# A change to a kernel

A Trainium2 kernel in raw Bass. Each change is traced through the code before it is run; then its result is given, and at the end why.

## The inputs

The reference program's inputs, by name, type and shape:

~~~text
x: float32 [8, 128, 512]
ctx_4096: float32 [8, 128, 512]
g_xattn: float32 [1]
g_ffn: float32 [1]
L0_xattn_Wq: float32 [1536, 512]
L0_xattn_Wk: float32 [384, 512]
L0_xattn_Wv: float32 [384, 512]
L0_xattn_Wo: float32 [512, 1536]
L0_ffn_gate_qweight: int32 [64, 1376]
L0_ffn_gate_scales: float32 [4, 1376]
L0_ffn_gate_qzeros: int32 [4, 172]
L0_ffn_gate_g_idx: int32 [512]
L0_ffn_up_qweight: int32 [64, 1376]
L0_ffn_up_scales: float32 [4, 1376]
L0_ffn_up_qzeros: int32 [4, 172]
L0_ffn_up_g_idx: int32 [512]
L0_ffn_down_qweight: int32 [172, 512]
L0_ffn_down_scales: float32 [10, 512]
L0_ffn_down_qzeros: int32 [10, 64]
L0_ffn_down_g_idx: int32 [1376]
~~~

## The kernel

This version passes the check below. Parts that the changes do not touch are left out, as marked.

~~~python
from contextlib import ExitStack
import concourse.bass as bass
from concourse import mybir
F32 = mybir.dt.float32
F32R = mybir.dt.float32r
I32 = mybir.dt.int32
ALU = mybir.AluOpType
ACT = mybir.ActivationFunctionType
AX = mybir.AxisListType
P = 128
BATCH, TOK, D = 8, 128, 512
HEADS, KV, HD = 16, 4, 96
GROUP = HEADS // KV
DC = D // P
PAIRS = BATCH // 2
QT = 3
TAIL = 32
INTER = 1376
NT = (INTER + P - 1) // P
LAST_N = INTER - (NT - 1) * P
SCALE = float(HD) ** -0.5
EPS = 1e-5
HIGH, LOW = 0, 1
PASSES = ((HIGH, HIGH), (HIGH, LOW), (LOW, HIGH))
PACK = 8
ZB = 2
# ... lines 27 to 36 stand in the diff
    P1 Q2.2 S3 O1 D1 Y0 R3 L
    P2 Q3.0 Q3.1 S4 O2 D2 Y1 R4 A
    P3 Q3.2 H0 S5 O3 D3 Y2 H1 R5
    P4 H2 H3 S6 O4 D4 Y3 R6
    P5 Q0.0 Q0.1 S7 O5 D5 Y4 R7
    P6 Q0.2 O6 K0 D6 Y5 K1
    K2 P7 O7 Y6 Q1.0 Q1.1 S8 Y7 R8 Q1.2 S9""".split()
LAST_STEPS = """
# ... lines 45 to 50 left out
    P5 S7 O5 D5 Y4 R7 T1 W0
    P6 X0 X1 O6 Y5 X2 T2
    P7 X3 O7 W1 Y6 X4 X5 Y7""".split()
EARLY = 6
W_EARLY = 2
# ... lines 56 to 66 stand in the diff
ATT_SPLIT = PRO_SPLIT + (PAIRS - 1) * PAIR_SPLIT + len(ring_jobs(LAST_STEPS)) - 2 * UNITS
ATT_JOBS = PRO_JOBS + (PAIRS - 1) * PAIR_JOBS + len(ring_jobs(pair_steps(True)))
# ... lines 69 to 88 stand in the diff
def dequant_blocks(i, last):
    out = [("gate", 0, i, P), ("gate", 1, i, P), ("up", 0, i, P), ("up", 1, i, P)]
    for k in range(3):
        if last and 3 * i + k >= NT:
            continue
        rows = LAST_N if last and 3 * i + k == NT - 1 else P
        out.append(("down", 0, i * 3 + k, rows))
    return out
BLOCKS_PER_PAIR = 7
ZROWS = GATE_GROUPS * ZB
ZTAB = 2 * ZROWS + DOWN_GROUPS
def build(nc, x, ctx, g_xattn, g_ffn, Wq, Wk, Wv, Wo, gate, up, down, out):
    quant = {"gate": gate, "up": up, "down": down}
    with ExitStack() as top:
        def sem(name):
            return top.enter_context(nc.semaphore(name))
        def sbuf(stack, name, shape, dt=F32):
            return stack.enter_context(nc.sbuf_tensor(name, shape, dt))
        x1_scratch = nc.dram_tensor("x1_scratch", (BATCH, TOK, D), F32, kind="Internal").ap()
        wgu_scratch = nc.dram_tensor("wgu_scratch", (2, DC, P, INTER), F32, kind="Internal").ap()
        wd_scratch = nc.dram_tensor("wd_scratch", (NT * P, D), F32, kind="Internal").ap()
# ... lines 110 to 112 left out
        ps_pt = top.enter_context(nc.psum_tensor("ps_pt", [P, 2, 512], F32))
        ps_ring = top.enter_context(nc.psum_tensor("ps_ring", [P, 2, 512], F32))
        ident = sbuf(top, "ident", [P, P])
        gates = sbuf(top, "gates", [P, 2])
        tgate = sbuf(top, "tgate", [P, 2])
# ... lines 118 to 121 left out
        rstd = sbuf(top, "rstd", [P, BATCH])
        xres = sbuf(top, "xres", [P, 2, D])
        att = ExitStack()
        wqT = sbuf(att, "wqT", [P, 2, DC, HEADS * HD], F32R)
        wkT = sbuf(att, "wkT", [P, 2, DC, KV * HD], F32R)
# ... lines 127 to 137 stand in the diff
        q3T = [sbuf(att, f"q3T{n}", [P, 2, 2 * TOK], F32R) for n in range(2)]
        v_sb = sbuf(att, "v_sb", [P, 2, 4, KV * HD], F32R)
        probs = sbuf(att, "probs", [P, 2, GROUP, 256])
        pT = sbuf(att, "pT", [P, 2, 2, 512], F32R)
        woT = sbuf(att, "woT", [P, KV * QT, D])
        oT = sbuf(att, "oT", [P, 2, QT, TOK])
        dq_t = sbuf(att, "dq_t", [P, 2, 2 * NB])
        dq_q = sbuf(att, "dq_q", [P, 2, NB], I32)
        gidx_i = sbuf(att, "gidx_i", [P, 2 * DC + NT], I32)
        gidx = sbuf(att, "gidx", [P, 2 * DC + NT])
        gneg = sbuf(att, "gneg", [P, 2 * DC + NT])
        idx = sbuf(att, "idx", [P, 2], I32)
        shift_row = sbuf(att, "shift_row", [P, 1], I32)
        shift_col = sbuf(att, "shift_col", [P, PACK], I32)
        rowno = sbuf(att, "rowno", [P, 1], I32)
        negmax = sbuf(att, "negmax", [P, 2, GROUP])
# ... lines 154 to 159 stand in the diff
        ffn = ExitStack()
        wgu = sbuf(ffn, "wgu", [P, NT, 2, 2, DC, P], F32R)
        st_gu = sbuf(ffn, "st_gu", [P, 2, 2, DC, P])
        x2T = sbuf(ffn, "x2T", [P, 2, DC, BATCH * TOK], F32R)
        wd = sbuf(ffn, "wd", [P, NT, 2, D], F32R)
        hidden = sbuf(ffn, "hidden", [P, 2, 2, 512], F32R)
        silu = sbuf(ffn, "silu", [P, 2, 512])
        res = sbuf(ffn, "res", [P, 4, D])
        st_d = sbuf(ffn, "st_d", [P, 2, D])
        ffn.close()
# ... lines 170 to 178 stand in the diff
        ln_done = sem("ln_done")
        tanh_done = sem("tanh_done")
        ring_full, ring_high, ring_free = sem("ring_full"), sem("ring_high"), sem("ring_free")
        s_full, maxed, expd, recip, normed = (sem(n) for n in ("s_full", "maxed", "expd", "recip", "normed"))
        pt_full, pt_high, pt_low = sem("pt_full"), sem("pt_high"), sem("pt_low")
        xres_in, x1_out = sem("xres_in"), sem("x1_out")
        gi_chain = sem("gi_chain")
        zraw_clear, zraw_in, table_out, z_chain = (sem(n) for n in ("zraw_clear", "zraw_in", "table_out", "z_chain"))
        gathered, q_in = [sem("gathered0"), sem("gathered1")], [sem("q_in0"), sem("q_in1")]
        idx_ready, unpacked, w_ready, w_out, dq_chain = (
            sem(n) for n in ("idx_ready", "unpacked", "w_ready", "w_out", "dq_chain"))
        stage_in = [sem("stage_in0"), sem("stage_in1")]
        stage_d_in = [sem("stage_d_in0"), sem("stage_d_in1")]
        gu_high, gu_low, d_high, d_low = (sem(n) for n in ("gu_high", "gu_low", "d_high", "d_low"))
        passed_v, passed_p = sem("passed_v"), sem("passed_p")
        x1_in = sem("x1_in")
        f_stat, f_mv, f_var, f_rstd, f_ln = (sem(n) for n in ("f_stat", "f_mv", "f_var", "f_rstd", "f_ln"))
        g_full, u_full, silu_done, h_done, h_high, h_low, down_done = (
            sem(n) for n in ("g_full", "u_full", "silu_done", "h_done", "h_high", "h_low", "down_done"))
# ... lines 198 to 222 stand in the diff
                sp.dma_start(dq_q[m * ZROWS:(m + 1) * ZROWS, 0, 0:NB // PACK],
                             quant[name][2].rearrange("g (b n) -> (g b) n", b=ZB)).then_inc(zraw_in, 16)
                sp.dma_start(table_gu[m, :, 0, :], quant[name][1].rearrange("g (b n) -> (g b) n", b=ZB)).then_inc(table_out, 16)
            sp.dma_start(dq_q[2 * ZROWS:2 * ZROWS + DOWN_GROUPS, 0, 0:D // PACK], down[2]).then_inc(zraw_in, 16)
            sp.dma_start(table_d[:, 0, :], down[1]).then_inc(table_out, 16)
            sp.wait_ge(z_chain, 2)
            zeros = dq_t[:, 1]
            for m in range(2):
                sp.dma_start(table_gu[m, :, 1, :], zeros[m * ZROWS:(m + 1) * ZROWS, 0:NB]).then_inc(table_out, 16)
            sp.dma_start(table_d[:, 1, :], zeros[2 * ZROWS:2 * ZROWS + DOWN_GROUPS, 0:D]).then_inc(table_out, 16)
            def raw_block(i, last, k):
                name, cb, t, rows = dequant_blocks(i, last)[k]
                qw = quant[name][0]
                width, cols = (NB, INTER) if name != "down" else (D, D)
                if k >= 2:
                    sp.wait_ge(w_out, i * (BLOCKS_PER_PAIR * 16) + (k - 1) * 16)
                src = bass.AP(qw.tensor, t * (P // PACK * cols) + cb * NB, [[cols, rows // PACK], [0, PACK], [1, width]])
                sp.dma_start(dq_q[0:rows, k % 2, 0:width], src).then_inc(q_in[k % 2], 16)
            def store_block(i, last, k):
                name, cb, t, rows = dequant_blocks(i, last)[k]
                sp.wait_ge(w_ready, i * BLOCKS_PER_PAIR + (k + 1))
                if name == "down":
                    dst = wd_scratch[bass.ds(t * P, rows)]
                    sp.dma_start(dst, dq_q[0:rows, k % 2, 0:D].bitcast(F32)).then_inc(w_out, 16)
                else:
                    dst = wgu_scratch[("gate", "up").index(name)].rearrange("c p n -> (c p) n")
                    sp.dma_start(dst[bass.ds(t * P, P), cb * NB:(cb + 1) * NB], dq_q[:, k % 2].bitcast(F32)).then_inc(w_out, 16)
            def load_gu(n):
# ... lines 251 to 253 left out
                for m in range(2):
                    src = wgu_scratch[m, :, :, n * P:n * P + w].rearrange("c p n -> p c n")
                    sp.dma_start(st_gu[:, n % 2, m, :, 0:w], src).then_inc(stage_in[n % 2], 16)
# ... lines 257 to 261 left out
            def body(i, last):
                ring = Ring(i, pair_steps(last))
                blocks = len(dequant_blocks(i, last))
                if last:
                    sp.wait_ge(ring_full, ring.first)
                    sp.dma_start(x1n[:], x1_scratch[0:EARLY].rearrange("m p d -> p m d")).then_inc(x1_in, 16)
# ... lines 268 to 274 stand in the diff
                    store_block(i, last, k)
                    if k + 2 < blocks:
                        raw_block(i, last, k + 2)
                    if last and k == 3:
                        load_gu(0)
# ... lines 280 to 282 left out
                for b in range(2):
                    sp.wait_ge(ring_free, ring.done(f"Y{UNITS - 2 + b}"))
                    sp.dma_start(x1_scratch[bass.ds(i * 2 + b, 1)].rearrange("b p d -> (b p) d"), xres[:, b]).then_inc(x1_out, 16)
                if not last:
                    sp.wait_ge(w_out, i * (BLOCKS_PER_PAIR * 16) + BLOCKS_PER_PAIR * 16)
                    sp.wait_ge(x1_out, i * 32 + 32)
                    sp.dma_start(xres[:], in_rows(x, i + 1)).then_inc(xres_in, 16)
# ... lines 290 to 294 left out
            sp.wait_ge(ring_free, ATT_JOBS)
# ... lines 296 to 313 left out
        def _(pool):
            nc.gpsimd.memset(ident[:], 0.0).then_inc(const_ready, 1)
# ... lines 316 to 320 left out
            nc.gpsimd.iota(shift_col[:], pattern=[[4, PACK]], base=0, channel_multiplier=0).then_inc(const_ready, 1)
# ... lines 322 to 324 left out
            def ffn_power(k):
                pool.wait_ge(f_var, k + 1)
                cols = slice(2 * k, 2 * k + 2)
                nc.gpsimd.tensor_tensor(out=rstd[:, cols], in0=veps[:, cols], in1=neg_half[:, cols], op=ALU.pow).then_inc(f_rstd, 1)
# ... lines 329 to 337 left out
            def gather(i, last, k):
                name, cb, t, rows = dequant_blocks(i, last)[k]
# ... lines 340 to 345 left out
                at = bass.IndirectOffsetOnAxis(ap=idx[0:rows, k % 2:k % 2 + 1], axis=0)
                nc.gpsimd.indirect_dma_start(dq_t[0:rows, k % 2, 0:2 * width], None, table.rearrange("g t n -> g (t n)"), at).then_inc(gathered[k % 2], 16)
            def rescale(i, last, k):
                name, cb, t, rows = dequant_blocks(i, last)[k]
# ... lines 350 to 352 left out
                nc.gpsimd.tensor_tensor(out=w, in0=w, in1=dq_t[0:rows, k % 2, 0:width], op=ALU.mult).then_inc(w_ready, 1)
# ... lines 354 to 381 left out
        def _(act):
            act.dma_start(gates[:, 0:1], bass.AP(g_xattn.tensor, 0, [[0, P], [1, 1]])).then_inc(small_in, 16)
            act.dma_start(gates[:, 1:2], bass.AP(g_ffn.tensor, 0, [[0, P], [1, 1]])).then_inc(small_in, 16)
            act.wait_ge(gi_chain, 1)
            act.dma_start(gidx_i[:, 0:DC], gate[3].rearrange("(c p) -> p c", p=P), allow_slow_non_contiguous=True).then_inc(small_in, 16)
            act.dma_start(gidx_i[:, DC:2 * DC], up[3].rearrange("(c p) -> p c", p=P), allow_slow_non_contiguous=True).then_inc(small_in, 16)
# ... lines 388 to 398 stand in the diff
                    nc.scalar.activation(dst[1], src[HD:P], ACT.Copy, scale=scale)
# ... lines 400 to 408 stand in the diff
                w = P if n < NT - 1 else LAST_N
                act.wait_ge(stage_in[n % 2], 32 * (n // 2 + 1))
                nc.scalar.activation(wgu[:, n, HIGH, :, :, 0:w], st_gu[:, n % 2, :, :, 0:w], ACT.Copy).then_inc(gu_high, 1)
            def follow(i, steps):
                ring = Ring(i, steps)
                def evacuate(job):
                    done, bank = ring.done(job), ring.bank(job)
                    if job[0] == "K":
                        j = int(job[1])
                        high(done, bank, [kT[0:HD, HIGH, j].rearrange("p (b t s) -> p t b s", b=2, t=2),
                                          k3T[TAIL * j:TAIL * (j + 1), HIGH].rearrange("p (b t s) -> p t b s", b=2, t=2)],
                             shape=(("p (t b s) -> p t b s",), {"b": 2, "t": 2}))
                    elif job[0] == "V":
                        high(done, bank, v_sb[:, HIGH, int(job[1])], KV * HD)
# ... lines 423 to 428 stand in the diff
                        high(done, bank, hT[:, HIGH, :, int(job[1]), :], shape=by_chunk)
                def exponentials(u):
                    act.wait_ge(maxed, i * UNITS + (u + 1))
                    for h in range(GROUP):
                        op = nc.scalar.activation(probs[:, u % 2, h], ps_scores[:, u % 2, h * 256:(h + 1) * 256], ACT.Exp,
                                                  bias=negmax[:, u % 2, h:h + 1], accum_out=sums[:, u % 2, h:h + 1])
                    op.then_inc(expd, 1)
                for step in steps:
                    if step in ring.split:
                        evacuate(step)
                    elif step[0] == "S":
# ... lines 440 to 445 stand in the diff
                            nc.scalar.activation(pT[:, HIGH, t], ps_pt[:, t], ACT.Copy).then_inc(pt_high, 1)
            def body(i, last):
                follow(i, pair_steps(last))
            follow(-1, PRO_STEPS)
# ... lines 450 to 452 left out
            act.wait_ge(ring_free, ATT_JOBS)
            act.wait_ge(w_ready, BLOCKS_PER_PAIR * PAIRS - 1)
            def split_d(n):
                w = P if n < NT - 1 else LAST_N
                act.wait_ge(stage_d_in[n % 2], 16 * (n // 2 + 1))
                nc.scalar.activation(wd[0:w, n, HIGH], st_d[0:w, n % 2], ACT.Copy).then_inc(d_high, 1)
            for hf in range(2):
                for n in range(NT):
                    w, at = (P if n < NT - 1 else LAST_N), hf * NT + n
                    act.wait_ge(g_full, at + 1)
                    if at >= 2:
                        act.wait_ge(h_low, at - 1)
                    nc.scalar.activation(silu[0:w, at % 2], ps_scores[0:w, at % 2, 0:512], ACT.Silu).then_inc(silu_done, 1)
# ... lines 466 to 470 left out
                    act.wait_ge(h_done, at + 1)
                    if at >= 2:
                        act.wait_ge(down_done, at - 1)
                    nc.scalar.activation(hidden[0:w, at % 2, HIGH], silu[0:w, at % 2], ACT.Copy).then_inc(h_high, 1)
# ... lines 475 to 477 left out
        def _(dve):
            nc.vector.memset(gidx_i[:], 0).then_inc(gi_chain, 1)
            nc.vector.memset(dq_q[:, 0, 0:NB // PACK], 0).then_inc(zraw_clear, 1)
            def layer_norm(i_next, wait_in):
                dve.wait_ge(x_in, wait_in)
                for m in range(2):
                    nc.vector.bn_stats(bn[:, m], xin[:, m]).then_inc(ln_stat, 1)
                base = i_next * 4
                dve.wait_ge(ln_stat, base + 2)
                dve.sem_inc(passed_v, 1)
                for m in range(2):
                    nc.vector.bn_aggr(mv[:, m], bn[:, m]).then_inc(ln_stat, 1)
                dve.wait_ge(ln_stat, base + 4)
                nc.vector.tensor_scalar(veps[:, 0:2], mv[:, 0:2, 1], EPS, None, ALU.add).then_inc(ln_var, 1)
            def layer_norm_apply(i_next):
                dve.wait_ge(ln_rstd, i_next + 1)
                for m in range(2):
                    op = nc.vector.tensor_scalar(xin[:, m], xin[:, m], mv[:, m, 0:1], rstd[:, m:m + 1], ALU.subtract, ALU.mult)
# ... lines 496 to 502 stand in the diff
                    if scale is None:
                        return nc.vector.tensor_tensor(dst, src, hi.bitcast(F32), ALU.subtract)
                    return nc.vector.scalar_tensor_tensor(out=dst, in0=src, scalar=scale, in1=hi.bitcast(F32), op0=ALU.mult,
                                                          op1=ALU.subtract)
                if isinstance(dst, list):
                    rest(dst[1], src[HD:P], hi[1])
                    dst, hi, src = dst[0], hi[0], src[0:HD]
                rest(dst, src, hi).then_inc(ring_free, 1)
# ... lines 511 to 548 stand in the diff
                split = ZB if name != "down" else 1
                cb += ZROWS if name == "up" else 0
                nc.vector.tensor_scalar(idx[:, k % 2:k % 2 + 1], gidx[:, bass.ds(col, 1)], float(split), float(cb), ALU.mult, ALU.add).then_inc(idx_ready, 1)
            def unpack(i, last, k):
                name, cb, t, rows = dequant_blocks(i, last)[k]
                width = NB if name != "down" else D
# ... lines 555 to 558 left out
                nc.vector.tensor_scalar(q, q, shift_row[0:rows, 0:1], PACK * 2 - 1, ALU.logical_shift_right,
                                        ALU.bitwise_and).then_inc(dq_chain, 1)
# ... lines 561 to 565 left out
            def x_low(m, done, bank):
                cols = slice(m * P, (m + 1) * P)
                low(done, bank, x2T[:, LOW, :, cols], x2T[:, HIGH, :, cols], shape=by_chunk)
            def ffn_norm(k, rows):
                for m in range(2):
                    nc.vector.bn_stats(bn[:, 2 * k + m], rows[:, m]).then_inc(f_stat, 1)
# ... lines 572 to 575 left out
                nc.vector.tensor_scalar(veps[:, 2 * k:2 * k + 2], mv[:, 2 * k:2 * k + 2, 1], EPS, None, ALU.add).then_inc(f_var, 1)
# ... lines 577 to 582 left out
            def split_gu(n):
                w = P if n < NT - 1 else LAST_N
                dve.wait_ge(gu_high, n + 1)
                nc.vector.tensor_tensor(wgu[:, n, LOW, :, :, 0:w], st_gu[:, n % 2, :, :, 0:w],
                                        wgu[:, n, HIGH, :, :, 0:w].bitcast(F32), ALU.subtract).then_inc(gu_low, 1)
            def follow(i, last, steps):
                ring = Ring(i, steps)
                blocks = len(dequant_blocks(i, last))
                def evacuate(job):
                    done, bank = ring.high(job), ring.bank(job)
                    if job[0] == "K":
                        j = int(job[1])
                        def dst(part):
                            return [kT[0:HD, part, j].rearrange("p (b t s) -> p t b s", b=2, t=2),
                                    k3T[TAIL * j:TAIL * (j + 1), part].rearrange("p (b t s) -> p t b s", b=2, t=2)]
                        low(done, bank, dst(LOW), dst(HIGH), shape=(("p (t b s) -> p t b s",), {"b": 2, "t": 2}))
                    elif job[0] == "V":
                        low(done, bank, v_sb[:, LOW, int(job[1])], v_sb[:, HIGH, int(job[1])], KV * HD)
                    elif job[0] == "Q":
                        q, j = int(job[1]) % 2, int(job[3])
# ... lines 603 to 608 stand in the diff
                        low(done, bank, hT[:, LOW, :, int(job[1]), :], hT[:, HIGH, :, int(job[1]), :], shape=by_chunk)
                def maxima(u):
                    dve.wait_ge(s_full, i * UNITS + (u + 1))
                    nc.vector.tensor_reduce(negmax[:, u % 2], ps_scores[:, u % 2].rearrange("p (h s) -> p h s", h=GROUP),
                                            AX.X, ALU.max, negate=True).then_inc(maxed, 1)
# ... lines 614 to 616 left out
                def attention_out(u):
                    kv, b = u // 2, u % 2
                    dve.wait_ge(ring_full, ring.done(f"O{u}"))
                    o = ps_ring[0:HD, ring.bank(f"O{u}")].rearrange("p (h q) -> p h q", h=GROUP)
                    tiles = oT[:, b]
                    for j in range(QT):
                        nc.vector.tensor_copy(tiles[HD:P, j], o[TAIL * j:TAIL * (j + 1), GROUP - 1])
                    nc.vector.tensor_copy(tiles[0:HD], o[:, 0:QT]).then_inc(ring_free, 1)
                def add_projection(u):
# ... lines 626 to 628 left out
                    else:
                        dve.wait_ge(ring_free, ring.done(f"Y{u - 2}"))
                    dve.wait_ge(ring_full, ring.done(f"Y{u}"))
                    nc.vector.scalar_tensor_tensor(out=xres[:, b], in0=ps_ring[:, ring.bank(f"Y{u}")], scalar=tgate[:, 0:1],
                                                   in1=xres[:, b], op0=ALU.mult, op1=ALU.add).then_inc(ring_free, 1)
                for step in steps:
# ... lines 635 to 637 left out
                    elif step[0] == "S":
                        maxima(n)
                    elif step[0] == "R":
                        reciprocals(n)
                    elif step[0] == "P":
                        for t in range(2):
                            dve.wait_ge(pt_high, i * (2 * UNITS) + (2 * n + t + 1))
# ... lines 645 to 650 stand in the diff
                        unpack(i, last, n)
# ... lines 652 to 658 stand in the diff
                        if n == 0:
                            dve.wait_ge(x1_in, 16)
                        ffn_norm(n, x1n[:, 2 * n:2 * n + 2])
                    elif step[0] == "T":
                        ffn_norm_apply(n, x1n[:, 2 * n:2 * n + 2], x1n[:, 2 * n:2 * n + 2])
                    elif step[0] == "W":
# ... lines 665 to 673 left out
            dve.wait_ge(ring_free, ATT_JOBS)
# ... lines 675 to 681 left out
            for hf in range(2):
                for n in range(NT):
                    w, at = (P if n < NT - 1 else LAST_N), hf * NT + n
                    dve.wait_ge(silu_done, at + 1)
                    dve.wait_ge(u_full, at + 1)
                    nc.vector.tensor_tensor(silu[0:w, at % 2], ps_scores[0:w, at % 2, 512:1024], silu[0:w, at % 2], ALU.mult).then_inc(h_done, 1)
# ... lines 688 to 692 left out
                    dve.wait_ge(h_high, at + 1)
                    nc.vector.tensor_tensor(hidden[0:w, at % 2, LOW], silu[0:w, at % 2],
                                            hidden[0:w, at % 2, HIGH].bitcast(F32), ALU.subtract).then_inc(h_low, 1)
# ... lines 696 to 698 left out
                for m in range(4):
                    dve.wait_ge(f_y_full, hf * 4 + m + 1)
                    bank = ps_pt[:, m] if m < 2 else ps_ring[:, m - 2]
                    nc.vector.scalar_tensor_tensor(out=res[:, m], in0=bank, scalar=tgate[:, 1:2], in1=res[:, m],
                                                   op0=ALU.mult, op1=ALU.add).then_inc(f_y_free, 1)
# ... lines 704 to 727 stand in the diff
                    op = nc.tensor.transpose(bank[:, c * P:(c + 1) * P], x1n[:, m % EARLY, c * P:(c + 1) * P], ident[:])
                return op
# ... lines 730 to 737 stand in the diff
                            op = nc.tensor.matmul(dst, stationary(a, c), moving(b, c), start=(c == 0 and n == 0),
                                                  stop=(c == DC - 1 and n == len(PASSES) - 1))
                    return op
                def project(job):
                    bank = open_slot(job)
                    if job[0] == "K":
                        cols = slice(int(job[1]) * P, (int(job[1]) + 1) * P)
                        op = product(bank, lambda a, c: wkT[:, a, c, cols], lambda b, c: hT[:, b, c])
                    elif job[0] == "V":
                        m = int(job[1])
                        op = product(bank[:, 0:KV * HD], lambda a, c: hT[:, a, c, m], lambda b, c: wvT[:, b, c])
                    elif job[0] == "Q":
# ... lines 750 to 762 stand in the diff
                def scores(u):
                    kv, b = u // 2 % KV, u % 2
                    if u == UNITS:
                        pe.wait_ge(ring_free, ring.done("K2"))
                    elif u == 2:
                        pe.wait_ge(ring_free, ring.first)
                    elif b == 0:
                        pe.wait_ge(ring_free, ring.done(f"Q{kv}.2"))
# ... lines 771 to 785 left out
                def attend(u):
                    kv, b = u // 2, u % 2
                    bank = open_slot(f"O{u}")
                    if u == 0:
                        pe.wait_ge(ring_free, ring.done("V3"))
                    for t in range(2):
                        pe.wait_ge(pt_low, i * (2 * UNITS) + (2 * u + t + 1))
                        block_ = b if t == 0 else 2 + b
                        for n, (pa, pb) in enumerate(PASSES):
                            op = nc.tensor.matmul(bank[0:HD], v_sb[:, pa, block_, kv * HD:(kv + 1) * HD], pT[:, pb, t],
                                                  start=(t == 0 and n == 0), stop=(t == 1 and n == len(PASSES) - 1))
                    op.then_inc(ring_full, 1)
                def project_out(u):
                    bank = open_slot(f"Y{u}")
                    pe.wait_ge(ring_free, ring.done(f"O{u}"))
                    for j in range(QT):
# ... lines 802 to 808 stand in the diff
            def body(i, last):
                follow(i, pair_steps(last))
            follow(-1, PRO_STEPS)
            with pe.Fori(0, PAIRS - 1, 1) as i:
                body(i, False)
            body(PAIRS - 1, True)
            def down_tile(hf, n):
                w, at = (P if n < NT - 1 else LAST_N), hf * NT + n
                pe.wait_ge(h_low, at + 1)
                if hf == 0:
                    pe.wait_ge(d_low, n + 1)
                if n == 0:
                    if hf == 0:
                        pe.wait_ge(ring_free, ATT_JOBS + BATCH - EARLY)
                    else:
                        pe.wait_ge(f_y_free, 4)
                for m in range(4):
                    bank = ps_pt[:, m] if m < 2 else ps_ring[:, m - 2]
# ... lines 827 to 833 left out
            for hf in range(2):
                tokens = slice(hf * 512, (hf + 1) * 512)
                for n in range(NT):
                    w, at = (P if n < NT - 1 else LAST_N), hf * NT + n
                    if hf == 0:
                        pe.wait_ge(gu_low, n + 1)
                    if at == 0:
                        pe.wait_ge(ring_free, ATT_JOBS)
                    for mat, full, cols in ((0, g_full, 0), (1, u_full, 512)):
                        if at >= 2:
                            pe.wait_ge(silu_done if mat == 0 else h_done, at - 1)
# ... lines 845 to 850 left out
                    if at == 0:
                        for m in range(EARLY, BATCH):
                            transpose_x(m, ps_ring[:, (ATT_BANK + m - EARLY) % 2]).then_inc(ring_full, 1)
# ... lines 854 to 858 left out
def kernel(**inputs):
# ... lines 860 to 865 left out
    for name in _INS:
        a = _np.ascontiguousarray(inputs[name])
        arrays[f"in_{name}_dram"] = a
        args.append(nc.dram_tensor(f"in_{name}_dram", a.shape, _mybir.dt.from_np(a.dtype), kind="ExternalInput").ap())
# ... lines 870 to 873 left out
~~~

## The check

Each version is built for the chip and then run in the instruction-level simulator with its race detector on. The run must end, and the outputs must be finite and agree with the reference within bounds. A version can fail by a data race, a semaphore race, a deadlock, NaN or inf, wrong values, a read of memory that it has not written, or a refusal by the build. The simulator fills memory that was never written with NaN and refuses most reads of bytes that still belong to an earlier tile. The race detector takes semaphore waits and drains, with what follows from them, as order. Queue order serves between TensorE's matmuls and transposes, except in the row-tile case below; on another engine it does not order a compute instruction's write after an earlier compute instruction's read, whatever the distance. It also counts as data races, when nothing orders them, two engines on one PSUM bank and 32-partition quadrant, reads included; two matmuls from different row tiles of one tiling mode into one bank and quadrant; and two Pool instructions in which different Q7 cores both read or both write the same 16 partitions, the cores being counted from each operand's start partition. A wait on an engine's compute instruction covers its earlier compute instructions. Most reads of SBUF or PSUM bytes last written under another tensor's name are refused, padding included.

## Change 1, to the kernel above

~~~diff
--- before.py
+++ after.py
@@ -27,10 +27,9 @@
 NB = INTER // ZB
 GATE_GROUPS, DOWN_GROUPS = D // P, INTER // P
 UNITS = 2 * KV
-NEXT_HEAD = "H0 H1 H2 H3"
-NEXT_Q0 = "Q0.0 Q0.1 Q0.2"
-NEXT_K = "K0 K1 K2"
-PRO_STEPS = f"{NEXT_HEAD} {NEXT_Q0} {NEXT_K} S8 Q1.0 Q1.1 R8 Q1.2 S9".split()
+PRO_STEPS = """
+    k0 k1 k2 H2 H3 H0 H1 K0 q0 K1 q1 K2 q2 Q0.0 v0 Q0.1 v1 Q0.2 v2 q3 q4 q5 Z
+    Q1.0 q6 q7 Q1.1 q8 q9 Q1.2 q10 q11 o0 o1 o2 o3 o4 o5 o6 o7 o8 o9 o10 o11 S8 S9 R8""".split()
 PAIR_STEPS = """
     V0 V1 R1 V2 V3
     P0 Q2.0 S2 O0 D0 Q2.1 R2
@@ -56,11 +55,9 @@
 def pair_steps(last):
     return LAST_STEPS if last else PAIR_STEPS
 def ring_jobs(steps):
-    return [s for s in steps if s[0] in "VQHKOYX"]
-W_SPLIT = 2 * QT + HEADS * HD // P
-W_JOBS = W_SPLIT + HEADS * HD // P
-PRO_JOBS = W_JOBS + len(ring_jobs(PRO_STEPS))
-PRO_SPLIT = W_SPLIT + len(ring_jobs(PRO_STEPS))
+    return [s for s in steps if s[0] in "VQHKOYXkvqo"]
+PRO_JOBS = len(ring_jobs(PRO_STEPS))
+PRO_SPLIT = PRO_JOBS - KV * QT
 PAIR_JOBS = len(ring_jobs(pair_steps(False)))
 PAIR_SPLIT = PAIR_JOBS - 2 * UNITS
 ATT_BANK = len(ring_jobs(LAST_STEPS)) % 2
@@ -69,20 +66,23 @@
 class Ring:
     def __init__(self, i, steps):
         self.jobs = ring_jobs(steps)
-        self.split = [j for j in self.jobs if j[0] not in "OY"]
+        self.split = [j for j in self.jobs if j[0] not in "OYo"]
         self.steps = steps
         if isinstance(i, int) and i < 0:
-            self.first, self.first_split = W_JOBS, W_SPLIT
-            self.before = self.first - 1
+            self.first, self.first_split, self.depth = 0, 0, 4
+            self.before = 0
         else:
             self.first, self.first_split = i * PAIR_JOBS + PRO_JOBS, i * PAIR_SPLIT + PRO_SPLIT
+            self.depth = 2
             self.before = self.first
     def bank(self, job):
-        return self.jobs.index(job) % 2
+        return self.jobs.index(job) % self.depth
     def done(self, job):
         return self.first + (self.jobs.index(job) + 1)
     def slot(self, job):
         n = self.jobs.index(job)
+        if isinstance(self.first, int) and self.depth == 4:
+            return max(n - 3, 0)
         return self.first + (n - 1) if n else self.before
     def high(self, job):
         return self.first_split + (self.split.index(job) + 1)
@@ -127,11 +127,6 @@
         wvT = sbuf(att, "wvT", [P, 2, DC, KV * HD], F32R)
         hT = sbuf(att, "hT", [P, 2, DC, 4, P], F32R)
         xin = sbuf(att, "xin", [P, 4, D])
-        with ExitStack() as raw:
-            wq_raw = sbuf(raw, "wq_raw", [P, KV * QT, D])
-            wk_raw = sbuf(raw, "wk_raw", [P, QT, D])
-            wv_raw = sbuf(raw, "wv_raw", [P, QT, D])
-            wo_raw = sbuf(raw, "wo_raw", [P, DC, KV * QT, P])
         kT = sbuf(att, "kT", [P, 2, QT, 512], F32R)
         k3T = sbuf(att, "k3T", [P, 2, 512], F32R)
         qT = [sbuf(att, f"qT{n}", [P, 2, QT, 2 * TOK], F32R) for n in range(2)]
@@ -154,6 +149,13 @@
         sums = sbuf(att, "sums", [P, 2, GROUP])
         rsums = sbuf(att, "rsums", [P, 2, GROUP])
         att.close()
+        with ExitStack() as before:
+            sbuf(before, "room_to_q3T", [P, (2 * DC * (HEADS + 2 * KV) * HD + 2 * DC * 4 * P) + 4 * D + 2 * QT * 512 + 2 * 512 + 2 * (QT + 1) * 4 * TOK])
+            wo_raw = sbuf(before, "wo_raw", [P, DC, HEADS * HD])
+            sbuf(before, "room_of_pT", [P, 2 * 4 * KV * HD + 8 * D - DC * HEADS * HD])
+            wq_raw = sbuf(before, "wq_raw", [P, KV * QT, D])
+            wk_raw = sbuf(before, "wk_raw", [P, QT, D])
+            wv_raw = sbuf(before, "wv_raw", [P, QT, D])
         with ExitStack() as early:
             sbuf(early, "room_of_wqT", [P, 2, DC, HEADS * HD])
             x1n = sbuf(early, "x1n", [P, EARLY, D])
@@ -170,9 +172,9 @@
         const_ready = sem("const_ready")
         shifts_ready = sem("shifts_ready")
         wk_in, wv_in, wo_in = sem("wk_in"), sem("wv_in"), sem("wo_in")
-        wq_in = sem("wq_in")
+        wq_in = [sem(f"wq_in{kv}") for kv in range(KV)]
         small_in = sem("small_in")
-        x_in = sem("x_in")
+        x_in, ctx_in = sem("x_in"), sem("ctx_in")
         ln_stat = sem("ln_stat")
         ln_var = sem("ln_var")
         ln_rstd = sem("ln_rstd")
@@ -198,25 +200,23 @@
         f_y_full, f_y_free = sem("f_y_full"), sem("f_y_free")
         res_in, o_out = sem("res_in"), sem("o_out")
         block = top.enter_context(nc.Block())
+        def ring_bank(n):
+            return ps_ring[:, n] if n < 2 else ps_pt[:, n - 2]
         def in_rows(src, i):
             return src[bass.ds(i * 2, 2)].rearrange("b p d -> p b d")
         @block.sync
         def _(sp):
             sp.dma_start(xin[:, 0:2, :], in_rows(x, 0)).then_inc(x_in, 16)
-            sp.dma_start(xin[:, 2:4, :], in_rows(ctx, 0)).then_inc(x_in, 16)
             sp.dma_start(wk_raw[0:HD], Wk[0:QT * HD].rearrange("(j p) d -> p j d", p=HD)).then_inc(wk_in, 16)
             sp.dma_start(wk_raw[HD:P], Wk[QT * HD:].rearrange("(j p) d -> p j d", p=TAIL)).then_inc(wk_in, 16)
-            sp.dma_start(wv_raw[:], Wv.rearrange("(j p) d -> p j d", p=P)).then_inc(wv_in, 16)
+            sp.dma_start(xin[:, 2:4, :], in_rows(ctx, 0)).then_inc(ctx_in, 16)
             for kv in range(KV):
                 rows, dst = Wq[kv * GROUP * HD:(kv + 1) * GROUP * HD], wq_raw[:, kv * QT:(kv + 1) * QT]
-                sp.dma_start(dst[0:HD], rows[0:QT * HD].rearrange("(j p) d -> p j d", p=HD)).then_inc(wq_in, 16)
-                sp.dma_start(dst[HD:P], rows[QT * HD:].rearrange("(j p) d -> p j d", p=TAIL)).then_inc(wq_in, 16)
-            for b in range(DC):
-                cols = Wo[b * P:(b + 1) * P].rearrange("p (k c) -> p k c", k=KV)
-                dst = wo_raw[:, b].rearrange("p (k j) e -> p k j e", k=KV)
-                for kv in range(KV):
-                    sp.dma_start(dst[:, kv, :, 0:HD], cols[:, kv, 0:QT * HD].rearrange("p (j e) -> p j e", j=QT)).then_inc(wo_in, 16)
-                    sp.dma_start(dst[:, kv, :, HD:P], cols[:, kv, QT * HD:].rearrange("p (j e) -> p j e", j=QT)).then_inc(wo_in, 16)
+                sp.dma_start(dst[0:HD], rows[0:QT * HD].rearrange("(j p) d -> p j d", p=HD)).then_inc(wq_in[kv], 16)
+                sp.dma_start(dst[HD:P], rows[QT * HD:].rearrange("(j p) d -> p j d", p=TAIL)).then_inc(wq_in[kv], 16)
+                if kv == 0:
+                    sp.dma_start(wv_raw[:], Wv.rearrange("(j p) d -> p j d", p=P)).then_inc(wv_in, 16)
+            sp.dma_start(wo_raw[:], Wo.rearrange("(b p) e -> p b e", p=P)).then_inc(wo_in, 16)
             sp.dma_start(xres[:], in_rows(x, 0)).then_inc(xres_in, 16)
             sp.wait_ge(zraw_clear, 1)
             for m, name in enumerate(("gate", "up")):
@@ -268,7 +268,7 @@
                 if not last:
                     sp.wait_ge(ring_full, ring.first)
                     sp.dma_start(xin[:, 0:2, :], in_rows(x, i + 1)).then_inc(x_in, 16)
-                    sp.dma_start(xin[:, 2:4, :], in_rows(ctx, i + 1)).then_inc(x_in, 16)
+                    sp.dma_start(xin[:, 2:4, :], in_rows(ctx, i + 1)).then_inc(ctx_in, 16)
                 raw_block(i, last, 0)
                 raw_block(i, last, 1)
                 for k in range(blocks):
@@ -388,11 +388,9 @@
             act.dma_start(gidx_i[:, 2 * DC:2 * DC + NT - 1],
                            down[3][0:(NT - 1) * P].rearrange("(c p) -> p c", p=P), allow_slow_non_contiguous=True).then_inc(small_in, 16)
             act.dma_start(gidx_i[0:LAST_N, 2 * DC + NT - 1:], down[3][(NT - 1) * P:].rearrange("(c p) -> p c", c=1), allow_slow_non_contiguous=True).then_inc(small_in, 16)
-            act.wait_ge(small_in, 96)
-            nc.scalar.activation(tgate[:], gates[:], ACT.Tanh).then_inc(tanh_done, 1)
             def high(job_done, bank, dst, cols=512, shape=None, scale=1.0):
                 act.wait_ge(ring_full, job_done)
-                src = ps_ring[:, bank, 0:cols]
+                src = ring_bank(bank)[:, 0:cols]
                 if shape:
                     src = src.rearrange(*shape[0], **shape[1])
                 if isinstance(dst, list):
@@ -400,9 +398,6 @@
                     dst, src = dst[0], src[0:HD]
                 nc.scalar.activation(dst, src, ACT.Copy, scale=scale).then_inc(ring_high, 1)
             by_chunk = (("p (c n) -> p c n",), {"c": DC})
-            for job in range(2 * QT + HEADS * HD // P):
-                dst, t = (wkT, job) if job < QT else (wvT, job - QT) if job < 2 * QT else (wqT, job - 2 * QT)
-                high(job + 1, job % 2, dst[:, HIGH, :, t * P:(t + 1) * P], shape=by_chunk)
             def x_high(m, done, bank):
                 high(done, bank, x2T[:, HIGH, :, m * P:(m + 1) * P], shape=by_chunk)
             def split_gu(n):
@@ -423,6 +418,9 @@
                     elif job[0] == "Q":
                         g, j = int(job[1]) % 2, int(job[3])
                         high(done, bank, [qT[g][0:HD, HIGH, j], q3T[g][TAIL * j:TAIL * (j + 1), HIGH]], 2 * TOK, scale=SCALE)
+                    elif job[0] in "kvq":
+                        dst, t = {"k": wkT, "v": wvT, "q": wqT}[job[0]], int(job[1:])
+                        high(done, bank, dst[:, HIGH, :, t * P:(t + 1) * P], shape=by_chunk)
                     elif job[0] == "X":
                         x_high(int(job[1]), done, bank)
                     else:
@@ -440,6 +438,9 @@
                         exponentials(int(step[1]))
                     elif step[0] == "W":
                         split_gu(int(step[1]))
+                    elif step == "Z":
+                        act.wait_ge(small_in, 96)
+                        nc.scalar.activation(tgate[:], gates[:], ACT.Tanh).then_inc(tanh_done, 1)
                     elif step[0] == "P":
                         for t in range(2):
                             act.wait_ge(pt_full, i * (2 * UNITS) + (2 * int(step[1]) + t + 1))
@@ -496,7 +497,7 @@
                 op.then_inc(ln_done, 1)
             def low(high_done, bank, dst, hi, cols=512, shape=None, scale=None):
                 dve.wait_ge(ring_high, high_done)
-                src = ps_ring[:, bank, 0:cols]
+                src = ring_bank(bank)[:, 0:cols]
                 if shape:
                     src = src.rearrange(*shape[0], **shape[1])
                 def rest(dst, src, hi):
@@ -511,38 +512,30 @@
             dve.wait_ge(const_ready, 5)
             nc.vector.tensor_scalar(shift_row[:], rowno[:], PACK - 1, 2, ALU.bitwise_and, ALU.logical_shift_left).then_inc(shifts_ready, 1)
             by_chunk = (("p (c n) -> p c n",), {"c": DC})
-            layer_norm(0, 32)
-            for job in range(2 * QT + HEADS * HD // P):
-                dst, t = (wkT, job) if job < QT else (wvT, job - QT) if job < 2 * QT else (wqT, job - 2 * QT)
-                low(job + 1, job % 2, dst[:, LOW, :, t * P:(t + 1) * P], dst[:, HIGH, :, t * P:(t + 1) * P], shape=by_chunk)
-                if job == 2:
-                    layer_norm_apply(0)
-            first = 2 * QT + HEADS * HD // P
-            for t in range(KV * QT):
-                job = first + t
-                dve.wait_ge(ring_full, job + 1)
-                nc.vector.tensor_copy(woT[:, t], ps_ring[:, job % 2]).then_inc(ring_free, 1)
-            dve.wait_ge(small_in, 96)
-            nc.vector.tensor_copy(gidx[:], gidx_i[:]).then_inc(gi_chain, 1)
-            dve.wait_ge(gi_chain, 2)
-            for cols, groups in ((slice(0, 2 * DC), GATE_GROUPS), (slice(2 * DC, 2 * DC + NT), DOWN_GROUPS)):
-                nc.vector.tensor_scalar(gneg[:, cols], gidx[:, cols], 0.0, float(groups), ALU.is_lt, ALU.mult).then_inc(gi_chain, 1)
-            dve.wait_ge(gi_chain, 4)
-            nc.vector.tensor_tensor(gidx[:], gidx[:], gneg[:], ALU.add).then_inc(gi_chain, 1)
-            dve.wait_ge(gi_chain, 5)
-            for cols, groups in ((slice(0, 2 * DC), GATE_GROUPS), (slice(2 * DC, 2 * DC + NT), DOWN_GROUPS)):
-                nc.vector.tensor_scalar(gidx[:, cols], gidx[:, cols], 0.0, float(groups - 1), ALU.max, ALU.min).then_inc(gi_chain, 1)
-            dve.wait_ge(gi_chain, 7)
-            dve.wait_ge(shifts_ready, 1)
-            dve.wait_ge(tanh_done, 1)
-            dve.wait_ge(zraw_in, 48)
-            zeros = dq_t[0:ZTAB, 1, 0:NB].bitcast(I32)
-            nc.vector.tensor_tensor(zeros.rearrange("p (c j) -> p c j", j=PACK),
-                                    dq_q[0:ZTAB, 0, 0:NB // PACK].unsqueeze(2).to_broadcast([ZTAB, NB // PACK, PACK]),
-                                    shift_col[0:ZTAB].unsqueeze(1).to_broadcast([ZTAB, NB // PACK, PACK]),
-                                    ALU.logical_shift_right).then_inc(z_chain, 1)
-            dve.wait_ge(z_chain, 1)
-            nc.vector.tensor_scalar(zeros, zeros, PACK * 2 - 1, None, ALU.bitwise_and).then_inc(z_chain, 1)
+            layer_norm(0, 16)
+            layer_norm_apply(0)
+            def small_work():
+                dve.wait_ge(small_in, 96)
+                nc.vector.tensor_copy(gidx[:], gidx_i[:]).then_inc(gi_chain, 1)
+                dve.wait_ge(gi_chain, 2)
+                for cols, groups in ((slice(0, 2 * DC), GATE_GROUPS), (slice(2 * DC, 2 * DC + NT), DOWN_GROUPS)):
+                    nc.vector.tensor_scalar(gneg[:, cols], gidx[:, cols], 0.0, float(groups), ALU.is_lt, ALU.mult).then_inc(gi_chain, 1)
+                dve.wait_ge(gi_chain, 4)
+                nc.vector.tensor_tensor(gidx[:], gidx[:], gneg[:], ALU.add).then_inc(gi_chain, 1)
+                dve.wait_ge(gi_chain, 5)
+                for cols, groups in ((slice(0, 2 * DC), GATE_GROUPS), (slice(2 * DC, 2 * DC + NT), DOWN_GROUPS)):
+                    nc.vector.tensor_scalar(gidx[:, cols], gidx[:, cols], 0.0, float(groups - 1), ALU.max, ALU.min).then_inc(gi_chain, 1)
+                dve.wait_ge(gi_chain, 7)
+                dve.wait_ge(shifts_ready, 1)
+                dve.wait_ge(tanh_done, 1)
+                dve.wait_ge(zraw_in, 48)
+                zeros = dq_t[0:ZTAB, 1, 0:NB].bitcast(I32)
+                nc.vector.tensor_tensor(zeros.rearrange("p (c j) -> p c j", j=PACK),
+                                        dq_q[0:ZTAB, 0, 0:NB // PACK].unsqueeze(2).to_broadcast([ZTAB, NB // PACK, PACK]),
+                                        shift_col[0:ZTAB].unsqueeze(1).to_broadcast([ZTAB, NB // PACK, PACK]),
+                                        ALU.logical_shift_right).then_inc(z_chain, 1)
+                dve.wait_ge(z_chain, 1)
+                nc.vector.tensor_scalar(zeros, zeros, PACK * 2 - 1, None, ALU.bitwise_and).then_inc(z_chain, 1)
             def indices(i, last, k):
                 name, cb, t, rows = dequant_blocks(i, last)[k]
                 col = {"gate": 0, "up": DC, "down": 2 * DC}[name] + t
@@ -603,6 +596,10 @@
                         def dst(part):
                             return [qT[q][0:HD, part, j], q3T[q][TAIL * j:TAIL * (j + 1), part]]
                         low(done, bank, dst(LOW), dst(HIGH), 2 * TOK, scale=SCALE)
+                    elif job[0] in "kvq":
+                        dst, t = {"k": wkT, "v": wvT, "q": wqT}[job[0]], int(job[1:])
+                        cols = slice(t * P, (t + 1) * P)
+                        low(done, bank, dst[:, LOW, :, cols], dst[:, HIGH, :, cols], shape=by_chunk)
                     elif job[0] == "X":
                         x_low(int(job[1]), done, bank)
                     else:
@@ -645,6 +642,11 @@
                             nc.vector.tensor_tensor(pT[:, LOW, t], ps_pt[:, t], pT[:, HIGH, t].bitcast(F32), ALU.subtract).then_inc(pt_low, 1)
                     elif step[0] == "O":
                         attention_out(n)
+                    elif step[0] == "o":
+                        dve.wait_ge(ring_full, ring.done(step))
+                        nc.vector.tensor_copy(woT[:, int(step[1:])], ring_bank(ring.bank(step))).then_inc(ring_free, 1)
+                    elif step == "Z":
+                        small_work()
                     elif step[0] == "Y":
                         add_projection(n)
                     elif step[0] == "D" and n < blocks:
@@ -652,7 +654,7 @@
                         if n + 2 < blocks:
                             indices(i, last, n + 2)
                     elif step == "L":
-                        layer_norm(i + 1, i * 32 + 64)
+                        layer_norm(i + 1, i * 16 + 32)
                     elif step == "A":
                         layer_norm_apply(i + 1)
                     elif step[0] == "N":
@@ -704,24 +706,6 @@
         @block.tensor
         def _(pe):
             pe.wait_ge(const_ready, 2)
-            def transpose_job(job, tiles):
-                if job >= 2:
-                    pe.wait_ge(ring_free, job - 1)
-                for c, t in enumerate(tiles):
-                    op = nc.tensor.transpose(ps_ring[:, job % 2, c * P:(c + 1) * P], t, ident[:])
-                op.then_inc(ring_full, 1)
-            pe.wait_ge(wk_in, 32)
-            for t in range(QT):
-                transpose_job(t, [wk_raw[:, t, c * P:(c + 1) * P] for c in range(DC)])
-            pe.wait_ge(wv_in, 16)
-            for t in range(QT):
-                transpose_job(QT + t, [wv_raw[:, t, c * P:(c + 1) * P] for c in range(DC)])
-            pe.wait_ge(wq_in, 32 * KV)
-            for t in range(KV * QT):
-                transpose_job(2 * QT + t, [wq_raw[:, t, c * P:(c + 1) * P] for c in range(DC)])
-            pe.wait_ge(wo_in, 32 * KV * DC)
-            for t in range(KV * QT):
-                transpose_job(2 * QT + KV * QT + t, [wo_raw[:, b, t] for b in range(DC)])
             def transpose_x(m, bank):
                 pe.wait_ge(f_ln, m // 2 + 1)
                 for c in range(DC):
@@ -730,8 +714,10 @@
             def follow(i, steps):
                 ring = Ring(i, steps)
                 def open_slot(job):
-                    pe.wait_ge(ring_free, ring.slot(job))
-                    return ps_ring[:, ring.bank(job)]
+                    slot = ring.slot(job)
+                    if not (isinstance(slot, int) and slot == 0):
+                        pe.wait_ge(ring_free, slot)
+                    return ring_bank(ring.bank(job))
                 def product(dst, stationary, moving):
                     for c in range(DC):
                         for n, (a, b) in enumerate(PASSES):
@@ -750,13 +736,28 @@
                         t = int(job[1]) * QT + int(job[3])
                         op = product(bank[:, 0:2 * TOK], lambda a, c: wqT[:, a, c, t * P:(t + 1) * P],
                                      lambda b, c: hT[:, b, c, 0:2])
+                    elif job[0] in "kvq":
+                        t = int(job[1:])
+                        raw, arrived, count = {"k": (wk_raw, wk_in, 32), "v": (wv_raw, wv_in, 16), "q": (wq_raw, wq_in[t // QT % KV], 32)}[job[0]]
+                        pe.wait_ge(arrived, count)
+                        for c in range(DC):
+                            op = nc.tensor.transpose(bank[:, c * P:(c + 1) * P], raw[:, t, c * P:(c + 1) * P], ident[:])
+                    elif job[0] == "o":
+                        kv, j = int(job[1:]) // QT, int(job[1:]) % QT
+                        pe.wait_ge(wo_in, 16)
+                        for b in range(DC):
+                            at = (kv * GROUP + QT) * HD + j * TAIL - HD
+                            nc.tensor.transpose(bank[:, b * P:(b + 1) * P], wo_raw[:, b, at:at + P], ident[:])
+                            at = (kv * GROUP + j) * HD
+                            op = nc.tensor.transpose(bank[0:HD, b * P:(b + 1) * P], wo_raw[:, b, at:at + HD], ident[:])
                     elif job[0] == "X":
                         op = transpose_x(int(job[1]), bank)
                     else:
                         m = int(job[1])
-                        if m == 0:
+                        if m < 2:
                             pe.wait_ge(ln_done, i + 2)
-                            pe.wait_ge(x_in, i * 32 + 64)
+                        else:
+                            pe.wait_ge(ctx_in, i * 16 + 32)
                         for c in range(DC):
                             op = nc.tensor.transpose(bank[:, c * P:(c + 1) * P], xin[:, m, c * P:(c + 1) * P], ident[:])
                     op.then_inc(ring_full, 1)
@@ -802,7 +803,7 @@
                         op = nc.tensor.matmul(bank, oT[:, u % 2, j], woT[:, u // 2 * QT + j], start=(j == 0), stop=(j == QT - 1))
                     op.then_inc(ring_full, 1)
                 for step in steps:
-                    if step in ring.split:
+                    if step in ring.split or step[0] == "o":
                         project(step)
                     elif step[0] in "SPOY":
                         {"S": scores, "P": transpose_probs, "O": attend, "Y": project_out}[step[0]](int(step[1]))
~~~

### Trace

1. The hunks in order.
 - Step lists: `PRO_STEPS` gains weight jobs `k v q o` and `Z`, with a new order.
 - `ring_jobs`, `PRO_JOBS`, `PRO_SPLIT`: ring counts.
 - `Ring`: prologue depth 4, `slot` returns `max(n - 3, 0)`, `split` leaves out `o`.
 - SBUF: the raw weights leave the kT region; new stack `before` after `att.close()`.
 - Semaphores: `wq_in` becomes four, `ctx_in` is new.
 - `ring_bank` maps banks 0..3 to ps_ring and ps_pt; SP loads are reordered and Wo is one DMA.
 - SP body: ctx rows signal `ctx_in`.
 - ACT: tanh moves to `Z`; `k v q` are evacuated in `follow`.
 - DVE: `small_work` at `Z`, woT copies at `o`, `layer_norm` counts 16 per load.
 - PE: the preamble of transposes is removed; `project` gains `kvq` and `o`, and its H waits change.

2. Counts. The ring order is k0 0, k1 1, k2 2, H2 3, H3 4, H0 5, H1 6, K0 7, q0 8, K1 9, q1 10, K2 11, q2 12, Q0.0 13, v0 14, Q0.1 15, v1 16, Q0.2 17, v2 18, q3 19, q4 20, q5 21, Q1.0 22, q6 23, q7 24, Q1.1 25, q8 26, q9 27, Q1.2 28, q10 29, q11 30, o0 31 to o11 42. That is 43 jobs. The old sum was 6+12+12+13 = 43. `PRO_SPLIT` = 43-12 = 31; the old value was 18+13 = 31. The later pairs keep their bases.

3. Bank reuse. Job n takes bank n % 4, last used by job n-4, whose release brings `ring_free` to n-3. `slot` returns n-3, so for n = 42 the wait is 39, which covers o7 (38) in the same bank 2. Jobs 0..3 skip the wait. V0 of pair 0 waits `self.before` = 43, so ps_pt is free before P0. Bank reuse closes with `return max(n - 3, 0)`.

4. Loads. wk_in reaches 32 and is waited at 32; each `wq_in[kv]` reaches 32, waited at 32; wv_in and wo_in reach 16, waited at 16. For i = -1 the ctx wait is `i * 16 + 32` = 16; for pair 0 it is 32, and the second ctx load is issued only after `sp.wait_ge(ring_full, ring.first)`. `layer_norm(0, 16)` and `i * 16 + 32` agree with one x load each. No count is off.

5. SBUF aliases, in fp32 elements per partition. `room_to_q3T` = 18432+4096+2048+3072+1024+4096 = 32768, the sum of wqT through q3T. Then wo_raw (6144) lies over v_sb (3072), probs (2048) and the first 1024 of pT. The 1024-element room ends pT. wq_raw (6144) lies exactly over woT; wk_raw (1536) over oT (768) and dq_t 0..767; wv_raw over dq_t 768..2303.
 - Can the woT copy at o0 overwrite wq_raw while q11 is read? DVE has already evacuated q11 through `dve.wait_ge(ring_high, high_done)`, which follows ACT's wait on q11's `ring_full`. Ordered.
 - Can `small_work` overwrite wv_raw (dq_t[:,1] begins at 1376)? `Z` comes after v2 in DVE order, and v2's evacuation follows its transposes. Ordered.
 - Can `exponentials(8)` overwrite wo_raw through probs? It waits `maxed`, which follows `s_full`, set by PE after o11. Ordered.

6. The `o` job. For kv=0, j=0 the first slice starts at 288-96 = 192; for kv=3, j=2 it starts at 1408 and ends at 1536, inside wo_raw. The first transpose fills 128 partitions, of which 96..127 hold the tail head; the second overwrites 0..95 with head j. Both are TensorE writes to one bank with K = 128, so one row tile. The Trainium skill states that matmuls start and complete in program order and that PSUM writes land in issue order. It closes.

7. Operand readiness on PE. In this ring the slot wait also has to stand for operands written by earlier jobs. Is that true for K0? K0 is `product(bank, lambda a, c: wkT[:, a, c, cols], lambda b, c: hT[:, b, c])`: the moving operand is hT over all four m. hT is written by ACT (`hT[:, HIGH, :, int(job[1]), :]`) and DVE (`hT[:, LOW, ...]`) when they evacuate H2, H3, H0 and H1. The last of these, H1, is job 6, so `ring_free` must reach 7.
 - K0's `open_slot` gives slot max(7-3, 0) = 4. `pe.wait_ge(ring_free, 4)` covers k0, k1, k2 and H2 only.
 - Other PE waits before K0: `const_ready` 2, `wk_in`, `ctx_in` 16, `ln_done` 1, and slots 1, 2, 3 for jobs 4, 5, 6. `ln_done` orders xin, not hT. The `K` branch itself has no wait.
 - wkT is safe: k0..k2 are within the 4.
 So reads of hT for m = 3, 0 and 1 are not ordered after the ACT and DVE writes.

8. Did the old code have another guard here? There, with depth 2, the order was H0 H1 H2 H3 Q0.0 Q0.1 Q0.2 K0: K0 was index 7 and its slot was `first + 6`, covering every earlier H. Q0.0 at index 4 had `first + 3`, covering H0 and H1, all it reads. The dependence rode on the slot wait, and depth 4 with the new order loosens it by two jobs.

9. Other consumers.
 - K1, job 9: slot 6 covers jobs 0..5, not H1 (job 6). The same fault for m = 1.
 - K2, job 11: slot 8, covers H1.
 - Q0.0, job 13: slot 10 covers q0 (job 8). Q0.1 waits 12 and covers q1; Q0.2 waits 14 and covers q2 (job 12).
 - Q1.0, job 22: slot 19 covers jobs 0..18. It reads wqT tile t = 3, written by q3, job 19, needing 20. A third place, short by one.
 - Q1.1 waits 22 and needs 21; Q1.2 waits 25 and needs 22. Both hold.
 - S8 waits `done("K2")` = 12, which no longer covers Q0.2, but o11's slot 39 comes earlier on PE and covers it.

10. Could the K0 overlap be harmless in time? PE issues K0 straight after H1's four transposes, while ACT has yet to see `ring_full` 7 and DVE `ring_high` 7. K0's first matmuls read hT HIGH chunks for m = 1, whose ACT copy needs those transposes finished. On the first trip hT was never written, so the read may also meet NaN fill. Either way the accesses have no ordering between PE and ACT/DVE.

11. Deadlock. DVE does `layer_norm` and its apply before any evacuation; these need x, `ln_rstd` from Pool and no ring job. `Z` on ACT needs only the small loads, and on DVE also SP's `zraw_in` 48 and `tanh_done`, which ACT gives at its own `Z` at the same list position. No cycle appears in the printed lines.

12. Forecast. Aliasing, counts, banks and loads all hold. The certain fault is K0: it reads hT after waiting only `ring_free` 4 where 7 is needed, with K1 and Q1.0 short as well. The missing order exists on every schedule, so the race detector should report a data race on hT; unwritten bytes or NaN from the same early read is the runner-up.

Verdict before the run: it fails with a data race (chance of passing: 3 in 100).

### Result

The version failed with a data race.

~~~text
RaceCondition: Single-core race (core 0)
READ(hT) without proper synchronization with prior op WRITE(hT) which is Activation instruction #11, but this READ is only synchronized with Activation instructions through #10.
Prior Instruction I-629 : ACT Activation wait:S[ring_full]>=5 out=[dt.float32r@hT_set+384:[[4096, 128], [512, 4], [1, 128]]] in=[dt.float32@ps_ring_set:[[1024, 128], [1, 512]], 0, 1, 0] func=ActivationFunctionType.Copy  update:S[ring_high]++1
Current Instruction I-2275 :  PE Matmult wait:S[ring_free]>=4 out=[dt.float32@ps_pt_set+512:[[1024, 128], [1, 512]]] in=[dt.float32r@hT_set:[[4096, 128], [1, 512]], dt.float32r@wkT_set:[[3072, 128], [1, 128]]] start_tensor_calc=True stop_tensor_calc=False tile_size=(128, 128) tile_position=(0, 0) 
~~~

## Trying a fix

Steps 7 and 9 found this. The Current Instruction, a PE Matmult with `ring_free` >= 4 and output ps_pt+512 (bank 3), is K0, job 7. The Prior Instruction, waiting `ring_full` >= 5, is H3's copy at hT+384. K0 and K1 need 7; Q1.0 needs 20.

~~~diff
--- before.py
+++ after.py
@@ -729,4 +729,6 @@
                     if job[0] == "K":
                         cols = slice(int(job[1]) * P, (int(job[1]) + 1) * P)
+                        if ring.depth == 4:
+                            pe.wait_ge(ring_free, ring.done("H1"))
                         op = product(bank, lambda a, c: wkT[:, a, c, cols], lambda b, c: hT[:, b, c])
                     elif job[0] == "V":
@@ -735,4 +737,6 @@
                     elif job[0] == "Q":
                         t = int(job[1]) * QT + int(job[3])
+                        if ring.depth == 4:
+                            pe.wait_ge(ring_free, ring.done(f"q{t}"))
                         op = product(bank[:, 0:2 * TOK], lambda a, c: wqT[:, a, c, t * P:(t + 1) * P],
                                      lambda b, c: hT[:, b, c, 0:2])
~~~

K0 and K1 now wait for 7, which covers every H job and k0 to k2; Q1.0 waits for 20, which covers q3. The awaited jobs all stand earlier in `PRO_STEPS` and DVE releases them in list order, so no cycle arises. No space or total changes. The risk left is a second fault behind the first, in the raw-weight aliases, the `o` transposes or a left-out line; the recount found none, so a pass is likely. Chance of passing: 83 in 100.

The patched version passed the check.

The run confirms that the race on hT is gone and that the check finds no other fault in the patched version; it was not run on a chip. The patch cures: K0, K1 and Q1.0 get the waits they lacked, and the other added waits only repeat what slots already cover. It gives up any start of K0 before H1's release, and keeps depth 4 and the new order. The Q1.0 wait was not tested alone.

## Why change 1 failed

The deciding rule is in the Trainium skill's page "Trainium Architecture — The Big Picture": engines run in parallel and synchronize only through semaphores. Before the change the slot wait of depth 2 protected the same `K` line. A chip would likely be harmed: K0 follows H1's transposes on the PE, while H1's hT copy must still wait for them.

The trace in hindsight. The forecast was right, and step 7 decided it. Steps 2, 3 and 9 hold on a recount: 43 jobs, and K1 and Q1.0 short as step 9 says. The two jobs in step 8 are the share of the depth alone: K0 had a wait two above its need (6 against 4) and now has one three below it (4 against 7), so the new order takes the other three. Depth 4 with the old order would still have covered every H job for K0. The failing run confirms the H3 part of step 7 and settles step 12's ranking of the race above NaN. The faults at K1 and Q1.0 were not run separately; the patched version adds both waits and passes. Step 11 rests in part on left-out Pool lines; the patched version's pass bears out that no deadlock occurs.

To carry over. When a ring is made deeper and its jobs are reordered, recount for each consumer whether the bank-reuse wait still covers the jobs that produce its operands. A slot of n-3 covers two jobs fewer than n-1.
